# A change to a kernel

A Trainium2 kernel in raw Bass. Each change is traced through the code before it is run; then its result is given, and at the end why.

## The inputs

From the reference program:

~~~python
kernel_name = 'mk_lm_tower_d1_tok_ids512_r4_e1dd5a'
~~~

The reference program's inputs, by name, type and shape:

~~~text
x: int32 [16, 256]
L0_tok_pos_table: float32 [512, 128]
L0_tok_nest_table: float32 [16, 128]
L0_tok_seg_table: float32 [8, 128]
L0_tok_W: float32 [384, 128]
L0_attn_w_qkv: float32 [1536, 128]
L0_attn_w_out: float32 [128, 512]
L0_attn_b_out: float32 [128]
L0_attn_proj: float32 [64, 64]
L0_ffn_Wg: float32 [128, 8]
L0_ffn_bg: float32 [8]
L0_ffn_W1: float32 [8, 128, 512]
L0_ffn_b1: float32 [8, 512]
L0_ffn_W2: float32 [8, 512, 128]
L0_ffn_b2: float32 [8, 128]
~~~

## The kernel

This version passes the check below. Parts that the changes do not touch are left out, as marked.

~~~python
from contextlib import ExitStack
import concourse.bass as bass
from concourse import mybir
class Steps:
    def __init__(self, eng, sem):
        self.eng, self.sem, self.base, self.count = eng, sem, 0, 0
    def done(self, instruction):
        self.add(instruction)
        self.wait()
    def add(self, instruction):
        instruction.then_inc(self.sem, 1)
        self.count += 1
    def wait(self):
        self.eng.wait_ge(self.sem, self.base + self.count)
def span(start, size):
    return slice(start, start + size) if isinstance(start, int) else bass.ds(start, size)
def wait(eng, sem, count):
    if not isinstance(count, int) or count > 0:
        eng.wait_ge(sem, count)
def lm_tower_kernel(nc, x, pos_table, nest_table, seg_table, tok_w, w_qkv, w_out, b_out, proj,
# ... lines 21 to 28 left out
    AX = mybir.AxisListType
    B, S = x.shape
    P = 128
    D = tok_w.shape[1]
    SEQS = B
    TILES = B * S // P
    HEADS, DH = 8, 64
    HC = HEADS // 2
    HD = HEADS * DH
    NNEST, NSEG = nest_table.shape[0], seg_table.shape[0]
    E = w_gate.shape[1]
    FF = w_one.shape[2]
    FC = FF // P
    TOP = 2
# ... lines 43 to 45 left out
    TR = SLOT * PARTS
    CHOICES = TOP * B * S
    CAP = B * S + P
    FTILES = CHOICES // P + E
    EMPTY = E * CAP
    EMPTIES = FTILES - CHOICES // P
# ... lines 52 to 59 stand in the diff
        for p in range(-2, L0):
            body(p, p % 2, p // 2)
        start = step.base + step.count if step else 0
        with eng.Fori(0, (L1 - L0) // 2) as i:
            if step:
                step.base, step.count = start + i * per, 0
            for a in range(2):
                body(2 * i + L0 + a, a, i + L0 // 2)
            if step:
# ... lines 69 to 93 stand in the diff
            return ctx.enter_context(nc.sbuf_tensor(name, shape, dt))
        def pb(name, shape):
# ... lines 96 to 99 left out
        before = sb("before", [P, P], bf16)
        ones = sb("ones", [P, P], bf16)
        part_ones = sb("part_ones", [TR, P], bf16)
# ... lines 103 to 108 stand in the diff
        token_id = sb("token_id", [P, TILES])
        tile_id = sb("tile_id", [P, FTILES])
# ... lines 111 to 122 left out
        w1_all = sb("w1_all", [P, E, FF])
        w1_hi = sb("w1_hi", [P, E * FF], f32r)
        w1_lo = sb("w1_lo", [P, E * FF], f32r)
        w2_all = sb("w2_all", [P, FC, E, D])
        b1_all = sb("b1_all", [P, E * FF])
        b2_all = sb("b2_all", [P, E * D])
# ... lines 129 to 137 left out
        table = sb("table", [TR, 2, D], bf16)
# ... lines 139 to 147 left out
        seg_count = sb("seg_count", [B, S], i32)
        seg_int = sb("seg_int", [B, S], i32)
# ... lines 150 to 159 stand in the diff
        qk_max = sb("qk_max", [P, 2, HEADS])
        q_prime = sb("q_prime", [P, 2, HD])
        k_prime = sb("k_prime", [P, 2, HD])
# ... lines 163 to 176 stand in the diff
        top = sb("top", [P, 2, E])
        top_id = sb("top_id", [P, 2, E], u32)
# ... lines 179 to 182 left out
        chosen_at = sb("chosen_at", [P, 2, TOP, E])
        mask = sb("mask", [P, 2, E], bf16)
        denom = sb("denom", [P, 2])
# ... lines 186 to 188 left out
        row_id = sb("row_id", [P, 2, 2, TOP], i32)
# ... lines 190 to 199 left out
        tile_expert = sb("tile_expert", [P, FTILES], i32)
        tile_row = sb("tile_row", [P, FTILES], i32)
# ... lines 202 to 213 stand in the diff
        y_first = w1_all[:, :, :].rearrange("p e (t d) -> p (e t) d", d=D)
        y_second = b1_all[:, :].rearrange("p (t d) -> p t d", d=D)
        ps_q = pb("ps_q", [P, HD])
        ps_k = pb("ps_k", [P, HD])
# ... lines 218 to 220 left out
        ps_oy = pb("ps_oy", [P, HD])
        ps_ln = pb("ps_ln", [P, HD])
        ps_ctx = ps_vc[:, 0:HC * (DH + 1)].rearrange("p (c d) -> p c d", c=HC)
        ps_slot, ps_up, ps_hT, ps_y = ps_ln, ps_q, ps_qT, (ps_oy, ps_vc)
        ids_dram = nc.dram_tensor("ids_dram", [2, B, S], bf16)
        slots_dram = nc.dram_tensor("slots_dram", [SLOTS, ROW], f32)
# ... lines 227 to 237 left out
        s_vec = sem("vector_chain")
# ... lines 239 to 250 left out
        s_h = sem("h_ready")
        s_mom, s_rstd = sem("moments_ready"), sem("rstd_ready")
        s_xhat = sem("xhat_ready")
        s_xT = sem("xT_done")
        s_xh, s_xl = sem("xT_hi_ready"), sem("xT_lo_ready")
        s_q, s_k, s_v = sem("q_done"), sem("k_done"), sem("v_done")
        s_qs, s_ks = sem("q_shifted"), sem("k_shifted")
        s_qp, s_kp, s_vo = sem("q_prime_ready"), sem("k_prime_ready"), sem("v_ready")
        s_c, s_cr = sem("context_done"), sem("context_ready")
        s_qT, s_qTr = sem("qT_done"), sem("qT_ready")
        s_o, s_or = sem("out_done"), sem("heads_out_ready")
        s_oT, s_oTr = sem("oT_done"), sem("oT_ready")
        s_y, s_h2 = sem("y_done"), sem("h2_ready")
        s_mom2, s_rstd2 = sem("moments2_ready"), sem("rstd2_ready")
        s_xhat2 = sem("xhat2_ready")
        s_x2T, s_x2Tr = sem("x2T_done"), sem("x2T_ready")
        s_lg, s_lgr = sem("logits_done"), sem("logits_read")
        s_below, s_exps = sem("logits_below_top"), sem("gate_exps_ready")
        s_mask = sem("mask_ready")
        s_rank, s_rankr = sem("ranks_done"), sem("ranks_read")
        s_id = sem("row_ids_ready")
        s_slots = [sem(f"rows_in_slots{a}") for a in range(2)]
        s_w1h, s_w1l = sem("w1_hi_ready"), sem("w1_lo_ready")
# ... lines 274 to 276 left out
        s_slot = [sem(f"slot_rows_in{a}") for a in range(RING)]
# ... lines 278 to 280 left out
        s_down, s_yb = sem("down_done"), sem("y_biased_ready")
        s_meta, s_yr = sem("slot_weights_ready"), sem("y_ready")
        s_placed = [sem(f"y_in_dram{a}") for a in range(RING)]
        s_back = [sem(f"y_in{c}") for c in range(TILES // Y_TILES)]
        s_tot = sem("total_ready")
# ... lines 286 to 289 left out
        def _(sp):
# ... lines 291 to 312 left out
            sp.dma_start(w1_all[:, :, :], w_one.rearrange("e d f -> d e f")).then_inc(s_w1, 16)
# ... lines 314 to 317 left out
            for e in range(E):
                sp.dma_start(w2_all[:, :, e, :], w_two[e, :, :].rearrange("(c p) d -> p c d", p=P)).then_inc(s_ffn_w, 16)
            sp.wait_ge(s_const, 1)
            sp.dma_start(slots_dram[EMPTY:SLOTS, :].rearrange("(n p) r -> p n r", p=P), empty_rows[:, :, :])\
                .then_inc(s_empty, 16)
            sp.wait_ge(s_tiles, 1)
            for e in range(E):
                at = sp.value_load(pad_at[0:1, e:e + 1], min_val=0, max_val=EMPTY - P)
                sp.dma_start(slots_dram[bass.ds(at, P), :], pad_rows[:, e, :]).then_inc(s_pad, 16)
            sp.wait_ge(s_pad, 16 * E)
# ... lines 328 to 340 stand in the diff
                at = c * Y_TILES * P
                for k, dst in enumerate((y_first, y_second)):
# ... lines 343 to 346 left out
        def _(pool):
# ... lines 348 to 352 left out
            step.done(nc.gpsimd.memset(ident[:, :], 0.0))
            nc.gpsimd.affine_select(out=ident[:, :], in_=ident[:, :], compare_op=ALU.not_equal, fill=1.0, base=0,
# ... lines 355 to 360 stand in the diff
            step.done(nc.gpsimd.memset(part_ones[:, :], 0.0))
            for r in range(PARTS):
# ... lines 363 to 384 left out
            nc.gpsimd.iota(empty_rows[:, :, D + E:ROW], [[P, EMPTIES], [0, E]], base=CHOICES + E * P,
                           channel_multiplier=1, allow_small_or_imprecise_dtypes=True).then_inc(s_const, 1)
# ... lines 387 to 411 stand in the diff
                    nc.gpsimd.indirect_dma_start(
                        y_dram[:, :], bass.IndirectOffsetOnAxis(place[:, a, :], 0),
                        y[:, a, :], None).then_inc(s_placed[a], 16)
            slot_tiles(pool, place_y, step, RING)
        @block.scalar
        def _(act):
# ... lines 418 to 422 left out
            nc.scalar.activation(rows_T[:, :], ps_q[:, 0:2 * P + 2 * TR], ACT.Copy).then_inc(s_t1c, 1)
            act.wait_ge(s_t1, 2)
            nc.scalar.activation(proj_T[:, :], ps_k[:, 0:P], ACT.Copy).then_inc(s_t1c, 1)
            act.wait_ge(s_t1, 3)
            nc.scalar.activation(out_w[:, :, :], ps_qT[:, :], ACT.Copy).then_inc(s_hi, 1)
            act.wait_ge(s_t1, 4)
            nc.scalar.activation(qkv_hi[:, 2, :], ps_vc[:, :], ACT.Copy).then_inc(s_hi, 1)
# ... lines 430 to 440 left out
            def k_exp(t, a):
                act.wait_ge(s_ks, t + 1)
                nc.scalar.activation(k_prime[:, a, :], k_prime[:, a, :], ACT.Exp).then_inc(s_kp, 1)
            def v_copy(t, a):
                act.wait_ge(s_v, t + 1)
                wait(act, s_c, t - 1)
                nc.scalar.activation(v_ones[:, a, :, 0:DH], ps_vc[:, :].rearrange("p (h d) -> p h d", h=HEADS),
                                     ACT.Copy).then_inc(s_vo, 1)
            def qT_copy(t, a):
                act.wait_ge(s_qT, t + 1)
                wait(act, s_o, t - 1)
                nc.scalar.activation(qT[:, a, :, :], ps_qT[:, :], ACT.Copy).then_inc(s_qTr, 1)
            def context_copy(t, a):
                act.wait_ge(s_c, t + 1)
                nc.scalar.activation(context[0:DH, a, :, 0, :], ps_ctx[0:DH], ACT.Copy)
                nc.scalar.activation(context[DH:P, a, :, 1, :], ps_ctx[DH:P], ACT.Copy).then_inc(s_cr, 1)
            def oT_copy(t, a):
                act.wait_ge(s_oT, t + 1)
                nc.scalar.activation(oT[:, a, :, :], ps_oy[:, :], ACT.Copy).then_inc(s_oTr, 1)
            def x2T_copy(p, a):
# ... lines 461 to 497 stand in the diff
                    nc.scalar.activation(sT_hi[:, a % 2, :], ps_slot[:, 0:P], ACT.Copy).then_inc(s_sh, 1)
                if live(n, FTILES):
                    act.wait_ge(s_hT, n + 1)
                    wait(act, s_down, n - 1)
                    nc.scalar.activation(hT[:, a % 2, :, :], ps_hT[:, :], ACT.Relu).then_inc(s_hTr, 1)
                if live(n - 1, FTILES):
                    b = (a - 1) % RING
                    act.wait_ge(s_yb, n)
                    if live(n - 1 - RING, FTILES):
                        act.wait_ge(s_placed[b], 16 * (i if b == a - 1 else i - 1))
                    nc.scalar.activation(y[:, b, :], y_biased[:, b % 2, :], ACT.Copy,
                                         scale=slot_w[:, b, :]).then_inc(s_yr, 1)
            slot_tiles(act, slot_tile)
            for c in range(TILES // Y_TILES):
                act.wait_ge(s_tot, c + 1)
# ... lines 513 to 517 left out
        def _(dve):
# ... lines 519 to 558 left out
            nc.vector.tensor_tensor(qkv_lo[:, 1, :], ps_out[:, 1, :], qkv_hi[:, 1, :].bitcast(f32),
                                    ALU.subtract).then_inc(s_wTc, 1)
            def hot(p, a):
# ... lines 562 to 570 stand in the diff
                    last = nc.vector.bn_aggr(mom[:, a, j, :], st[:, j, :])
# ... lines 572 to 596 stand in the diff
                                        ALU.subtract).then_inc(out_sem, 1)
            def divide(t, a):
                dve.wait_ge(s_o, t + 1)
                heads = ps_out[:, :, 0:HC * (DH + 1)].rearrange("p r (c d) -> p r c d", c=HC)
                step.done(nc.vector.tensor_scalar(d_sum[:, :].rearrange("p (r c) -> p r c", r=2), heads[:, :, :, DH],
                                                  D_EPS, None, ALU.add))
                step.done(nc.vector.reciprocal(d_inv[:, :], d_sum[:, :]))
                nc.vector.tensor_tensor(
# ... lines 605 to 624 stand in the diff
                nc.vector.tensor_tensor(below[:, :, :], top[:, :, :], top[:, :, 0:1].to_broadcast([P, 2, E]),
                                        ALU.subtract).then_inc(s_below, 1)
                for j in range(2):
                    last = nc.vector.max_index(top_id[:, j, :], top[:, j, :], logits[:, j, :])
                step.done(last)
                step.done(nc.vector.tensor_tensor(
                    chosen[:, :, :, :], expert_id[:, None, None, :].to_broadcast([P, 2, TOP, E]),
# ... lines 632 to 637 stand in the diff
                                                         ALU.mult, ALU.add))
                step.done(nc.vector.tensor_scalar(denom[:, :], denom[:, :], 1.0, None, ALU.add))
                step.done(nc.vector.reciprocal(weight[:, :, 0], denom[:, :]))
                step.done(nc.vector.tensor_tensor(weight[:, :, 1], weight[:, :, 0], exps[:, :, 1], ALU.mult))
                step.done(nc.vector.tensor_tensor(chosen_w[:, :, :, :], chosen[:, :, :, :],
                                                  weight[:, :, :, None].to_broadcast([P, 2, TOP, E]), ALU.mult))
# ... lines 644 to 650 stand in the diff
                                                  next_row[:, None, :].to_broadcast([P, 2, E]), ALU.add))
                nc.vector.tensor_tensor(next_row[:, :], ps_ln[:, 2 * E:3 * E], next_row[:, :], ALU.add)\
# ... lines 653 to 704 stand in the diff
            sequences(dve, step, sequence, 42)
            step.done(nc.vector.tensor_tensor(rows_used[:, :], next_row[:, :], expert_at[:, 0:E], ALU.subtract))
# ... lines 707 to 720 left out
            nc.vector.scalar_tensor_tensor(tile_row[:, :], tile_id[:, :], float(P), first_f[:, :], ALU.mult, ALU.add)
            nc.vector.tensor_scalar(tile_expert[:, :], expert_f[:, :], float(E - 1), None, ALU.min)
# ... lines 723 to 755 stand in the diff
            pe.wait_ge(s_emb_w, 16 * EMB_DMAS)
            idn = ident[:, :]
# ... lines 758 to 760 left out
            nc.tensor.transpose(ps_q[:, 2 * P + TR:2 * P + 2 * TR], seg_rows[:, :], ident[0:TR, 0:TR]).then_inc(s_t1, 1)
            pe.wait_ge(s_att_w, 16 * ATT_DMAS)
            nc.tensor.transpose(ps_k[:, 0:P], proj_diag[:, :], idn).then_inc(s_t1, 1)
# ... lines 764 to 784 left out
            pe.wait_ge(s_hi, 4)
            pe.wait_ge(s_const, 1)
# ... lines 787 to 799 stand in the diff
            def product(n, ps, a, j, out_sem):
                for m, (w, xt) in enumerate(((qkv_hi, xT_hi), (qkv_lo, xT_hi), (qkv_hi, xT_lo))):
                    last = nc.tensor.matmul(ps[:, :], xt[:, a, j * P:j * P + P], w[:, n, :], start=(m == 0), stop=(m == 2))
                last.then_inc(out_sem, 1)
            def q_product(t, p, a, j):
                pe.wait_ge(s_xl, p + 1)
                wait(pe, s_qs, t)
                product(0, ps_q, a, j, s_q)
            def k_product(t, a, j):
                wait(pe, s_ks, t)
                product(1, ps_k, a, j, s_k)
            def v_product(t, a, j):
                wait(pe, s_cr, t)
                product(2, ps_vc, a, j, s_v)
            def q_transpose(t, a):
                pe.wait_ge(s_qp, t + 1)
                wait(pe, s_qTr, t)
# ... lines 817 to 827 left out
            def out_product(t, a):
                pe.wait_ge(s_cr, t + 1)
                pe.wait_ge(s_qTr, t + 1)
                wait(pe, s_or, t)
                for c in range(HC):
                    at = c % 2 * 2 * (DH + 1)
# ... lines 834 to 836 left out
            def o_transpose(t, a):
                pe.wait_ge(s_or, t + 1)
                wait(pe, s_h2, t)
                for c in range(HC):
                    last = nc.tensor.transpose(ps_oy[:, c * P:c * P + P], heads_out[:, a, c * P:c * P + P], idn)
                last.then_inc(s_oT, 1)
            def y_product(t, a):
                pe.wait_ge(s_oTr, t + 1)
                nc.tensor.matmul(ps_oy[:, 0:D], part_ones[:, :], table[:, 1, :], start=True, stop=False)
                for c in range(HC):
                    last = nc.tensor.matmul(ps_oy[:, 0:D], oT[:, a, c, :], out_w[:, c, :], start=False, stop=(c == HC - 1))
# ... lines 848 to 866 stand in the diff
                nc.tensor.matmul(ps_ln[:, 2 * E:3 * E], ones[:, :], mask[:, 0, :], start=True, stop=False)
                nc.tensor.matmul(ps_ln[:, 2 * E:3 * E], ones[:, :], mask[:, 1, :], start=False, stop=True)\
                    .then_inc(s_rank, 1)
            def sequence(p, a, half):
                for j in range(2):
                    t = 2 * p + j
                    np_, na, nj = (p, a, 1) if j == 0 else (p + 1, 1 - a, 0)
# ... lines 874 to 913 stand in the diff
                    wait(pe, s_sl, n + 2)
                    nc.tensor.transpose(ps_slot[:, 0:P], slot_rows[:, b, 0:D], idn).then_inc(s_sT, 1)
                if live(n, FTILES):
                    pe.wait_ge(s_hid, n + 1)
                    wait(pe, s_hTr, n)
                    for c in range(FC):
# ... lines 920 to 942 stand in the diff
_OUT = (16, 256, 128)
# ... lines 944 to 958 left out
~~~

## The check

Each version is built for the chip and then run in the instruction-level simulator with its race detector on. The run must end, and the outputs must be finite and agree with the reference within bounds. A version can fail by a data race, a semaphore race, a deadlock, NaN or inf, wrong values, a read of memory that it has not written, or a refusal by the build. The simulator fills memory that was never written with NaN and refuses most reads of bytes that still belong to an earlier tile.

## Change 1, to the kernel above

~~~diff
--- before.py
+++ after.py
@@ -52,8 +52,9 @@
     SLOTS = EMPTY + EMPTIES * P
     ROW = D + 2 * E
     PLACES = CHOICES + E * P + EMPTIES * P
-    L0, L1 = 2, SEQS - 2
-    RING = 4
+    L0, L1 = 4, SEQS - 2
+    AHEAD = 5
+    RING = 6
     def live(n, count=SEQS):
         return not isinstance(n, int) or 0 <= n < count
     def sequences(eng, step, body, per=None):
@@ -69,25 +70,30 @@
                 assert step.count == per, step.count
         if step:
             step.base, step.count = start + per * ((L1 - L0) // 2), 0
-        for p in range(L1, SEQS + 2):
+        for p in range(L1, SEQS + 3):
             body(p, p % 2, p // 2)
-    def slot_tiles(eng, body, step=None, per=None):
-        for n in range(-2, 0):
-            body(n, n % RING, n // RING)
-        for n in range(RING):
-            body(n, n, 0)
+    def slot_tiles(eng, body, step=None, per=None, table=None, top=E - 1, ahead=0):
+        def load(first, number):
+            return {k: eng.value_load(table[0:1, span(first + ahead + k, 1)], min_val=0, max_val=top)
+                    for k in range(number + 1) if table is not None and live(first + ahead + k, FTILES)}
+        values = load(0, RING)
+        for n in range(-2, RING):
+            body(n, n % RING, n // RING, values.get(n), values.get(n + 1))
         start = step.base + step.count if step else 0
         with eng.Fori(1, FTILES // RING - 1) as i:
+            values = load(i * RING, RING)
             if step:
                 step.base, step.count = start + (i - 1) * per, 0
             for a in range(RING):
-                body(i * RING + a, a, i)
+                body(i * RING + a, a, i, values[a] if values else None, values[a + 1] if values else None)
             if step:
                 assert step.count == per, step.count
         if step:
             step.base, step.count = start + per * (FTILES // RING - 2), 0
-        for n in range(FTILES - RING, FTILES + 2):
-            body(n, n % RING, n // RING)
+        first = FTILES - RING
+        values = load(first, RING)
+        for n in range(first, FTILES + 2):
+            body(n, n % RING, n // RING, values.get(n - first), values.get(n - first + 1))
     ctx = ExitStack()
     with ctx:
         def sb(name, shape, dt=f32):
@@ -103,6 +109,7 @@
         minus_half = sb("minus_half", [P, 2])
         ln_eps = sb("ln_eps", [P, 2])
         spare = sb("spare", [P, 2])
+        zero = sb("zero", [P, 2])
         table_id = sb("table_id", [TR, 1])
         expert_id = sb("expert_id", [P, E])
         expert_at = sb("expert_at", [P, E + 1])
@@ -150,10 +157,10 @@
         segments = sb("segments", [B, S], bf16)
         row_of = sb("row_of", [TR, B * S], bf16)
         one_hot = sb("one_hot", [TR, 2, S], bf16)
-        h = sb("h", [P, 2, 2, D])
         stats = sb("stats", [P, 2, 6])
         moments = sb("moments", [P, 2, 2, 2])
         rstd = sb("rstd", [P, 2, 2])
+        shift = sb("shift", [P, 2, 2])
         xhat = sb("xhat", [P, 2, 2, D])
         xT_hi = sb("xT_hi", [P, 2, S], f32r)
         xT_lo = sb("xT_lo", [P, 2, S], f32r)
@@ -163,14 +170,15 @@
         v_ones = sb("v_ones", [P, 2, HEADS, DH + 1])
         context = sb("context", [P, 2, HC, 2, DH + 1])
         qT = sb("qT", [P, 2, HC, P])
+        d_sum = sb("d_sum", [P, HEADS])
         d_inv = sb("d_inv", [P, HEADS])
-        d_sum = sb("d_sum", [P, HEADS])
         heads_out = sb("heads_out", [P, 2, HD])
         oT = sb("oT", [P, 2, HC, P])
-        h2 = sb("h2", [P, TILES, D])
+        h = sb("h", [P, TILES, D])
         stats2 = sb("stats2", [P, 2, 6])
         moments2 = sb("moments2", [P, 2, 2, 2])
         rstd2 = sb("rstd2", [P, 2, 2])
+        shift2 = sb("shift2", [P, 2, 2])
         rows = sb("rows", [P, 2, 2, ROW])
         x2T = sb("x2T", [P, 2, S])
         logits = sb("logits", [P, 2, E])
@@ -202,12 +210,12 @@
         pad_at = sb("pad_at", [P, E], i32)
         spent = qkv_rows[:, :, :].rearrange("p a c -> p (a c)")
         slot_rows = spent[:, 0:RING * ROW].rearrange("p (a r) -> p a r", a=RING)
-        y = spent[:, RING * ROW:RING * (ROW + D)].rearrange("p (a d) -> p a d", a=RING)
+        y = heads_out[:, :, :].rearrange("p a c -> p (a c)")[:, 0:RING * D].rearrange("p (a d) -> p a d", a=RING)
         sT_hi = sb("sT_hi", [P, 2, P], f32r)
         sT_lo = sb("sT_lo", [P, 2, P], f32r)
         hidden = q_prime[:, :, :]
         hT = k_prime[:, :, :].rearrange("p a (c t) -> p a c t", c=FC)
-        y_biased = spent[:, RING * (ROW + D):RING * (ROW + D) + 2 * D].rearrange("p (a d) -> p a d", a=2)
+        y_biased = spent[:, RING * ROW:RING * ROW + 2 * D].rearrange("p (a d) -> p a d", a=2)
         slot_w = sb("slot_w", [P, RING, 1])
         place = sb("place", [P, RING, 1], i32)
         Y_TILES = 8
@@ -328,13 +336,18 @@
             sp.wait_ge(s_empty, 16)
             for a in range(2):
                 sp.wait_ge(s_slots[a], 16 * 2 * TOP * SEQS // 2)
-            def load_slots(n, a, i):
-                if live(n + 2, FTILES):
-                    b = (a + 2) % RING
-                    wait(sp, s_yr, n + 2 - RING + 1)
-                    at = sp.value_load(tile_row[0:1, span(n + 2, 1)], min_val=0, max_val=SLOTS - P)
+            def load_slots(n, at):
+                sp.dma_start(slot_rows[:, n % RING, :], slots_dram[bass.ds(at, P), :]).then_inc(s_slot[n % RING], 16)
+            for n in range(AHEAD - 2):
+                load_slots(n, sp.value_load(tile_row[0:1, n:n + 1], min_val=0, max_val=SLOTS - P))
+            def load_ahead(n, a, i, at, after):
+                if live(n + AHEAD, FTILES):
+                    b = (a + AHEAD) % RING
+                    wait(sp, s_yb, n + AHEAD - RING + 1)
+                    if at is None:
+                        at = sp.value_load(tile_row[0:1, n + AHEAD:n + AHEAD + 1], min_val=0, max_val=SLOTS - P)
                     sp.dma_start(slot_rows[:, b, :], slots_dram[bass.ds(at, P), :]).then_inc(s_slot[b], 16)
-            slot_tiles(sp, load_slots)
+            slot_tiles(sp, load_ahead, table=tile_row, top=SLOTS - P, ahead=AHEAD)
             for a in range(RING):
                 sp.wait_ge(s_placed[a], 16 * FTILES // RING)
             for c in range(TILES // Y_TILES):
@@ -355,6 +368,7 @@
                                     pattern=[[-1, P]], channel_multiplier=1).then_inc(s_ident, 1)
             nc.gpsimd.memset(minus_half[:, :], -0.5)
             nc.gpsimd.memset(ln_eps[:, :], LN_EPS)
+            nc.gpsimd.memset(zero[:, :], 0.0)
             for r in range(PARTS):
                 step.done(nc.gpsimd.iota(table_id[SLOT * r:SLOT * r + SLOT, :], [[0, 1]], base=0, channel_multiplier=1,
                                          allow_small_or_imprecise_dtypes=True))
@@ -387,25 +401,34 @@
             def take_wait():
                 step.wait()
                 step.add(nc.gpsimd.tensor_tensor(spare[:, :], minus_half[:, :], ln_eps[:, :], ALU.add))
-            def one_over_std(p, a, mom, rs, mom_sem, out_sem):
+            def scale_and_shift(p, a, mom, rs, sh, mom_sem, out_sem):
                 pool.wait_ge(mom_sem, p + 1)
                 step.done(nc.gpsimd.tensor_tensor(rs[:, a, :], mom[:, a, :, 1], ln_eps[:, :], ALU.add))
-                nc.gpsimd.tensor_tensor(rs[:, a, :], rs[:, a, :], minus_half[:, :], ALU.pow).then_inc(out_sem, 1)
+                step.done(nc.gpsimd.tensor_tensor(rs[:, a, :], rs[:, a, :], minus_half[:, :], ALU.pow))
+                step.done(nc.gpsimd.tensor_tensor(sh[:, a, :], mom[:, a, :, 0], rs[:, a, :], ALU.mult))
+                nc.gpsimd.tensor_tensor(sh[:, a, :], zero[:, :], sh[:, a, :], ALU.subtract).then_inc(out_sem, 1)
+            def scatter(p, a):
+                pool.wait_ge(s_id, p + 1)
+                take_wait()
+                for j in range(2):
+                    for k in range(TOP):
+                        nc.gpsimd.indirect_dma_start(
+                            slots_dram[:, :], bass.IndirectOffsetOnAxis(row_id[:, a, j, k:k + 1], 0),
+                            rows[:, a, j, :], None).then_inc(s_slots[a], 16)
             def sequence(p, a, half):
-                if live(p + 1):
-                    one_over_std(p + 1, 1 - a, moments, rstd, s_mom, s_rstd)
+                if live(p):
+                    pool.wait_ge(s_w1h, p + 1)
+                    at = span(p * (E * FF // SEQS), E * FF // SEQS)
+                    nc.gpsimd.tensor_tensor(w1_lo[:, at], w1_all[:, :, :].rearrange("p e f -> p (e f)")[:, at],
+                                            w1_hi[:, at].bitcast(f32), ALU.subtract).then_inc(s_w1l, 1)
+                if live(p - 3):
+                    scatter(p - 3, 1 - a)
+                if live(p + 2):
+                    scale_and_shift(p + 2, a, moments, rstd, shift, s_mom, s_rstd)
                 if live(p - 1):
-                    one_over_std(p - 1, 1 - a, moments2, rstd2, s_mom2, s_rstd2)
-                if live(p - 2):
-                    pool.wait_ge(s_id, p - 1)
-                    take_wait()
-                    for j in range(2):
-                        for k in range(TOP):
-                            nc.gpsimd.indirect_dma_start(
-                                slots_dram[:, :], bass.IndirectOffsetOnAxis(row_id[:, a, j, k:k + 1], 0),
-                                rows[:, a, j, :], None).then_inc(s_slots[a], 16)
-            sequences(pool, step, sequence, 6)
-            def place_y(n, a, i):
+                    scale_and_shift(p - 1, 1 - a, moments2, rstd2, shift2, s_mom2, s_rstd2)
+            sequences(pool, step, sequence, 14)
+            def place_y(n, a, i, here, after):
                 if live(n, FTILES):
                     pool.wait_ge(s_yr, n + 1)
                     take_wait()
@@ -461,37 +484,49 @@
                 act.wait_ge(s_x2T, p + 1)
                 nc.scalar.activation(x2T[:, a, :], ps_ln[:, 0:S], ACT.Copy).then_inc(s_x2Tr, 1)
             def w1_high(p):
-                nc.scalar.activation(w1_hi[:, span(p * (E * FF // SEQS), E * FF // SEQS)],
-                                     w1_all[:, :, :].rearrange("p e f -> p (e f)")
-                                     [:, span(p * (E * FF // SEQS), E * FF // SEQS)], ACT.Copy).then_inc(s_w1h, 1)
+                at = span(p * (E * FF // SEQS), E * FF // SEQS)
+                nc.scalar.activation(w1_hi[:, at], w1_all[:, :, :].rearrange("p e f -> p (e f)")[:, at],
+                                     ACT.Copy).then_inc(s_w1h, 1)
+            def normalize(p, a, rs, sh, dst, rstd_sem, out_sem):
+                act.wait_ge(rstd_sem, p + 1)
+                for k in range(2):
+                    last = nc.scalar.activation(dst(k), h[:, span(2 * p + k, 1), :].rearrange("p o d -> p (o d)"),
+                                                ACT.Identity, bias=sh[:, a, k:k + 1], scale=rs[:, a, k:k + 1])
+                last.then_inc(out_sem, 1)
             def sequence(p, a, half):
                 for j in range(2):
                     t = 2 * p + j
+                    if j == 1 and live(p - 2):
+                        x2T_copy(p - 2, a)
                     if live(p):
                         context_copy(t, j)
+                    if live(t - 1, TILES):
+                        oT_copy(t - 1, 1 - j)
+                    if j == 0 and live(p + 1):
+                        wait(act, s_xT, p)
+                        normalize(p + 1, 1 - a, rstd, shift, lambda k: xhat[:, 1 - a, k, :], s_rstd, s_xhat)
                     if live(t + 1, TILES):
                         q_exp(t + 1, 1 - j)
                     if j == 0 and live(p + 1):
                         xT_high(p + 1, 1 - a)
+                    if j == 0 and live(p - 2):
+                        wait(act, s_slots[a], 16 * 2 * TOP * (half - 1))
+                        normalize(p - 2, a, rstd2, shift2, lambda k: rows[:, a, k, 0:D], s_rstd2, s_xhat2)
                     if live(t + 1, TILES):
                         k_exp(t + 1, 1 - j)
-                    if j == 1 and live(p - 1):
-                        x2T_copy(p - 1, 1 - a)
                     if live(t + 1, TILES):
                         v_copy(t + 1, 1 - j)
-                    if live(p):
-                        oT_copy(t, j)
                     if live(t + 1, TILES):
                         qT_copy(t + 1, 1 - j)
-                    if j == 0 and live(p):
+                    if j == 1 and live(p):
                         w1_high(p)
-                    if j == 1 and live(p - 1):
-                        act.wait_ge(s_below, p)
+                    if j == 1 and live(p - 2):
+                        act.wait_ge(s_below, p - 1)
                         nc.scalar.activation(exps[:, :, :], below[:, :, :], ACT.Exp).then_inc(s_exps, 1)
             act.wait_ge(s_ctx0, 3)
             act.wait_ge(s_w1, 16)
             sequences(act, None, sequence)
-            def slot_tile(n, a, i):
+            def slot_tile(n, a, i, here, after):
                 if live(n + 2, FTILES):
                     act.wait_ge(s_sT, n + 3)
                     wait(act, s_up, n + 1)
@@ -562,9 +597,9 @@
                 wait(dve, s_emb, p - 1)
                 nc.vector.tensor_scalar(one_hot[:, a, :], row_of[:, span(p * S, S)], table_id[:, 0:1], None,
                                         ALU.is_equal).then_inc(s_hot, 1)
-            def stats_of(src, st):
-                for j in range(2):
-                    last = nc.vector.bn_stats(st[:, j, :], src(j))
+            def stats_of(p, st):
+                for j in range(2):
+                    last = nc.vector.bn_stats(st[:, j, :], h[:, span(2 * p + j, 1), :].rearrange("p o d -> p (o d)"))
                 step.add(last)
             def moments_of(a, st, mom, out_sem):
                 for j in range(2):
@@ -572,25 +607,19 @@
                 last.then_inc(out_sem, 1)
             def embed(p, a):
                 dve.wait_ge(s_emb, p + 1)
-                wait(dve, s_h2, 2 * p - 2)
-                nc.vector.tensor_tensor(h[:, a, :, :], ps_ln[:, 0:S].rearrange("p (a d) -> p a d", a=2),
+                nc.vector.tensor_tensor(h[:, span(2 * p, 2), :], ps_ln[:, 0:S].rearrange("p (a d) -> p a d", a=2),
                                         pos_part[:, :, :], ALU.add).then_inc(s_h, 1)
-                dve.wait_ge(s_h, p + 1)
-                stats_of(lambda j: h[:, a, j, :], stats)
-            def normalize(p, a, src, mom, rs, dst, rstd_sem, out_sem):
-                dve.wait_ge(rstd_sem, p + 1)
-                for j in range(2):
-                    last = nc.vector.tensor_scalar(dst(j), src(j), mom[:, a, j, 0:1], rs[:, a, j:j + 1],
-                                                   ALU.subtract, ALU.mult)
-                last.then_inc(out_sem, 1)
             def xT_low(p, a):
                 dve.wait_ge(s_xh, p + 1)
                 nc.vector.tensor_tensor(xT_lo[:, a, :], ps_ln[:, 0:S], xT_hi[:, a, :].bitcast(f32),
                                         ALU.subtract).then_inc(s_xl, 1)
-            def shift(t, a, ps, dst, n, done_sem, free_sem, out_sem):
+            def shift_by_max(t, a, ps, dst, n, done_sem, free_sem, out_sem, between=None):
                 heads = ps[:, :].rearrange("p (h f) -> p h f", h=HEADS)
                 dve.wait_ge(done_sem, t + 1)
-                step.done(nc.vector.tensor_reduce(qk_max[:, n, :], heads, AX.X, ALU.max))
+                step.add(nc.vector.tensor_reduce(qk_max[:, n, :], heads, AX.X, ALU.max))
+                if between:
+                    between()
+                step.wait()
                 wait(dve, free_sem, t - 1)
                 nc.vector.tensor_tensor(dst[:, a, :].rearrange("p (h f) -> p h f", h=HEADS), heads,
                                         qk_max[:, n, :, None].to_broadcast([P, HEADS, DH]),
@@ -605,20 +634,15 @@
                     heads_out[:, a, :].rearrange("p (r c d) -> p r c d", r=2, c=HC), heads[:, :, :, 0:DH],
                     d_inv[:, :].rearrange("p (r c) -> p r c", r=2)[:, :, :, None].to_broadcast([P, 2, HC, DH]),
                     ALU.mult).then_inc(s_or, 1)
-            def residual(t, a, j):
+            def residual(t):
                 dve.wait_ge(s_y, t + 1)
-                nc.vector.tensor_tensor(h2[:, span(t, 1), :].rearrange("p o d -> p (o d)"), ps_oy[:, 0:D],
-                                        h[:, a, j, :], ALU.add).then_inc(s_h2, 1)
-            def w1_low(p):
-                dve.wait_ge(s_w1h, p + 1)
-                at = span(p * (E * FF // SEQS), E * FF // SEQS)
-                nc.vector.tensor_tensor(w1_lo[:, at], w1_all[:, :, :].rearrange("p e f -> p (e f)")[:, at],
-                                        w1_hi[:, at].bitcast(f32), ALU.subtract).then_inc(s_w1l, 1)
+                at = h[:, span(t, 1), :].rearrange("p o d -> p (o d)")
+                nc.vector.tensor_tensor(at, ps_oy[:, 0:D], at, ALU.add).then_inc(s_h2, 1)
             def read_logits(p):
                 dve.wait_ge(s_lg, p + 1)
                 nc.vector.tensor_tensor(logits[:, :, :], ps_ln[:, 0:2 * E].rearrange("p (j e) -> p j e", j=2),
                                         gate_b[:, None, :].to_broadcast([P, 2, E]), ALU.add).then_inc(s_lgr, 1)
-            def choose(p, a):
+            def choose(p):
                 for j in range(2):
                     last = nc.vector.max(top[:, j, :], logits[:, j, :])
                 step.done(last)
@@ -632,6 +656,7 @@
                     top_id[:, :, 0:TOP, None].to_broadcast([P, 2, TOP, E]), ALU.is_equal))
                 nc.vector.tensor_tensor(mask[:, :, :], chosen[:, :, 0, :], chosen[:, :, 1, :], ALU.add)\
                     .then_inc(s_mask, 1)
+            def weigh(p, a):
                 dve.wait_ge(s_exps, p + 1)
                 step.done(nc.vector.tensor_reduce(denom[:, :], exps[:, :, :], AX.X, ALU.add))
                 step.done(nc.vector.scalar_tensor_tensor(denom[:, :], denom[:, :], TOP_EPS, exps[:, :, 1],
@@ -644,7 +669,7 @@
                 nc.vector.tensor_tensor(rows[:, a, :, D:D + E], chosen_w[:, :, 0, :], chosen_w[:, :, 1, :], ALU.add)
                 nc.vector.scalar_tensor_tensor(rows[:, a, :, D + E:ROW], chosen[:, :, 1, :], float(B * S),
                                                token_id[:, span(2 * p, 2), None].to_broadcast([P, 2, E]),
-                                               ALU.mult, ALU.add)
+                                               ALU.mult, ALU.add).then_inc(s_id, 1)
             def give_rows(p, a):
                 dve.wait_ge(s_rank, p + 1)
                 step.done(nc.vector.tensor_tensor(row_at[:, :, :], ps_ln[:, 0:2 * E].rearrange("p (j e) -> p j e", j=2),
@@ -653,52 +678,49 @@
                     .then_inc(s_rankr, 1)
                 step.done(nc.vector.tensor_tensor(chosen_at[:, :, :, :], chosen[:, :, :, :],
                                                   row_at[:, :, None, :].to_broadcast([P, 2, TOP, E]), ALU.mult))
-                nc.vector.tensor_reduce(row_id[:, a, :, :], chosen_at[:, :, :, :], AX.X, ALU.max).then_inc(s_id, 1)
+                nc.vector.tensor_reduce(row_id[:, a, :, :], chosen_at[:, :, :, :], AX.X, ALU.max)
             def sequence(p, a, half):
                 for j in range(2):
                     t = 2 * p + j
                     more = live(t + 1, TILES)
+                    if live(t - 2, TILES):
+                        residual(t - 2)
+                    if j == 1 and live(p + 2):
+                        embed(p + 2, a)
+                    if j == 0 and live(p - 3):
+                        give_rows(p - 3, 1 - a)
+                        weigh(p - 3, 1 - a)
+                    if j == 1 and live(p - 1):
+                        dve.wait_ge(s_h2, 2 * p)
+                    if j == 1 and live(p + 2):
+                        dve.wait_ge(s_h, p + 3)
+                    def statistics():
+                        if j == 1 and live(p - 1):
+                            stats_of(p - 1, stats2)
+                        if j == 1 and live(p + 2):
+                            stats_of(p + 2, stats)
+                    if more:
+                        shift_by_max(t + 1, 1 - j, ps_q, q_prime, 0, s_q, s_qT, s_qs, statistics)
+                    elif j == 1:
+                        statistics()
+                        step.wait()
+                    if j == 1 and live(p + 2):
+                        moments_of(a, stats, moments, s_mom)
+                    if j == 1 and live(p - 1):
+                        moments_of(1 - a, stats2, moments2, s_mom2)
+                    if more:
+                        shift_by_max(t + 1, 1 - j, ps_k, k_prime, 1, s_k, s_c, s_ks)
+                    if j == 1 and live(p - 2):
+                        read_logits(p - 2)
+                        dve.wait_ge(s_lgr, p - 1)
                     if j == 0 and live(p + 1):
-                        embed(p + 1, 1 - a)
-                    if j == 0 and live(p - 1):
-                        dve.wait_ge(s_h2, 2 * p)
-                        stats_of(lambda k: h2[:, span(2 * p - 2 + k, 1), :].rearrange("p o d -> p (o d)"), stats2)
-                    if more:
-                        shift(t + 1, 1 - j, ps_q, q_prime, 0, s_q, s_qT, s_qs)
-                    elif j == 0:
-                        step.wait()
-                    if j == 0 and live(p + 1):
-                        moments_of(1 - a, stats, moments, s_mom)
-                    if j == 0 and live(p - 1):
-                        moments_of(1 - a, stats2, moments2, s_mom2)
+                        xT_low(p + 1, 1 - a)
                     if live(p):
                         divide(t, j)
-                    if j == 0 and live(p - 2):
-                        give_rows(p - 2, a)
-                    if j == 0 and live(p + 1):
-                        normalize(p + 1, 1 - a, lambda k: h[:, 1 - a, k, :], moments, rstd,
-                                  lambda k: xhat[:, 1 - a, k, :], s_rstd, s_xhat)
-                    if more:
-                        shift(t + 1, 1 - j, ps_k, k_prime, 1, s_k, s_c, s_ks)
-                    if j == 0 and live(p + 1):
-                        xT_low(p + 1, 1 - a)
-                    if j == 0 and live(p - 1):
-                        wait(dve, s_slots[1 - a], 16 * 2 * TOP * (half - 1 if a == 0 else half))
-                        normalize(p - 1, 1 - a, lambda k: h2[:, span(2 * p - 2 + k, 1), :].rearrange("p o d -> p (o d)"),
-                                  moments2, rstd2, lambda k: rows[:, 1 - a, k, 0:D], s_rstd2, s_xhat2)
                     if j == 0 and live(p + 2):
                         hot(p + 2, a)
-                    if j == 1 and live(p - 1):
-                        read_logits(p - 1)
-                        dve.wait_ge(s_lgr, p)
-                    if live(p):
-                        residual(t, a, j)
-                    elif j == 1 and live(p - 1):
-                        step.done(nc.vector.tensor_copy(denom[:, :], logits[:, :, 0]))
-                    if j == 0 and live(p):
-                        w1_low(p)
-                    if j == 1 and live(p - 1):
-                        choose(p - 1, 1 - a)
+                    if j == 1 and live(p - 2):
+                        choose(p - 2)
             dve.wait_ge(s_row, 16 * 2 * PARTS)
             dve.wait_ge(s_gate_w, 16 * GATE_DMAS)
             dve.wait_ge(s_const, 1)
@@ -723,33 +745,31 @@
             nc.vector.tensor_copy(pad_at[:, :], next_row[:, :]).then_inc(s_tiles, 1)
             dve.wait_ge(s_tiles, 1)
             dve.wait_ge(s_ffn_w, 16 * (E + 2))
-            def slot_tile(n, a, i):
+            def slot_tile(n, a, i, here, after):
                 if live(n + 2, FTILES):
                     dve.wait_ge(s_sh, n + 3)
                     nc.vector.tensor_tensor(sT_lo[:, a % 2, :], ps_slot[:, 0:P], sT_hi[:, a % 2, :].bitcast(f32),
                                             ALU.subtract).then_inc(s_sl, 1)
                 if live(n + 1, FTILES):
-                    e = dve.value_load(tile_expert[0:1, span(n + 1, 1)], min_val=0, max_val=E - 1)
                     dve.wait_ge(s_up, n + 2)
                     wait(dve, s_hT, n)
-                    nc.vector.tensor_tensor(hidden[:, (a + 1) % 2, :], ps_up[:, :], b1_all[:, bass.ds(e * FF, FF)],
+                    nc.vector.tensor_tensor(hidden[:, (a + 1) % 2, :], ps_up[:, :], b1_all[:, bass.ds(after * FF, FF)],
                                             ALU.add).then_inc(s_hid, 1)
                 if live(n, FTILES):
-                    e = dve.value_load(tile_expert[0:1, span(n, 1)], min_val=0, max_val=E - 1)
                     dve.wait_ge(s_down, n + 1)
                     wait(dve, s_yr, n - 1)
                     if live(n - RING, FTILES):
                         dve.wait_ge(s_placed[a], 16 * i)
-                    nc.vector.tensor_copy(slot_w[:, a, :], slot_rows[:, a, bass.ds(e + D, 1)])
-                    nc.vector.tensor_copy(place[:, a, :], slot_rows[:, a, bass.ds(e + (D + E), 1)])
-                    nc.vector.tensor_tensor(y_biased[:, a % 2, :], ps_y[a % 2][:, 0:D], b2_all[:, bass.ds(e * D, D)],
+                    nc.vector.tensor_copy(slot_w[:, a, :], slot_rows[:, a, bass.ds(here + D, 1)])
+                    nc.vector.tensor_copy(place[:, a, :], slot_rows[:, a, bass.ds(here + (D + E), 1)])
+                    nc.vector.tensor_tensor(y_biased[:, a % 2, :], ps_y[a % 2][:, 0:D], b2_all[:, bass.ds(here * D, D)],
                                             ALU.add).then_inc(s_yb, 1)
-            slot_tiles(dve, slot_tile)
+            slot_tiles(dve, slot_tile, table=tile_expert)
             for c in range(TILES // Y_TILES):
                 at = slice(c * Y_TILES, c * Y_TILES + Y_TILES)
                 dve.wait_ge(s_back[c], 16 * TOP)
                 step.done(nc.vector.tensor_tensor(y_first[:, at, :], y_first[:, at, :], y_second[:, at, :], ALU.add))
-                nc.vector.tensor_tensor(y_first[:, at, :], y_first[:, at, :], h2[:, at, :], ALU.add).then_inc(s_tot, 1)
+                nc.vector.tensor_tensor(y_first[:, at, :], y_first[:, at, :], h[:, at, :], ALU.add).then_inc(s_tot, 1)
         @block.tensor
         def _(pe):
             pe.wait_ge(s_ident, 1)
@@ -787,13 +807,17 @@
             pe.wait_ge(s_gate_w, 16 * GATE_DMAS)
             def embed(p, a):
                 pe.wait_ge(s_hot, p + 1)
-                wait(pe, s_lgr, p - 2)
+                wait(pe, s_x2Tr, p - 3)
                 for j in range(2):
                     last = nc.tensor.matmul(ps_ln[:, j * D:j * D + D], one_hot[:, a, j * P:j * P + P], table[:, 0, :],
                                             start=True, stop=True)
                 last.then_inc(s_emb, 1)
             def x_transpose(p, a):
                 pe.wait_ge(s_xhat, p + 1)
+                if live(p - 4):
+                    pe.wait_ge(s_rankr, p - 3)
+                else:
+                    pe.wait_ge(s_h, p + 1)
                 for j in range(2):
                     last = nc.tensor.transpose(ps_ln[:, j * P:j * P + P], xhat[:, a, j, :], idn)
                 last.then_inc(s_xT, 1)
@@ -848,19 +872,23 @@
                 last.then_inc(s_y, 1)
             def x2_transpose(p, a):
                 pe.wait_ge(s_xhat2, p + 1)
+                if live(p + 3):
+                    pe.wait_ge(s_xl, p + 4)
+                else:
+                    pe.wait_ge(s_rankr, p)
                 for j in range(2):
                     last = nc.tensor.transpose(ps_ln[:, j * P:j * P + P], rows[:, a, j, 0:D], idn)
                 last.then_inc(s_x2T, 1)
             def gate_product(p, a):
                 pe.wait_ge(s_x2Tr, p + 1)
+                if live(p + 4):
+                    pe.wait_ge(s_h, p + 5)
                 for j in range(2):
                     last = nc.tensor.matmul(ps_ln[:, j * E:j * E + E], x2T[:, a, j * P:j * P + P], gate_w[:, :],
                                             start=True, stop=True)
                 last.then_inc(s_lg, 1)
             def rank_product(p):
                 pe.wait_ge(s_mask, p + 1)
-                if live(p + 3):
-                    pe.wait_ge(s_h, p + 4)
                 nc.tensor.matmul(ps_ln[:, 0:E], before[:, :], mask[:, 0, :], start=True, stop=True)
                 nc.tensor.matmul(ps_ln[:, E:2 * E], before[:, :], mask[:, 1, :], start=True, stop=False)
                 nc.tensor.matmul(ps_ln[:, E:2 * E], ones[:, :], mask[:, 0, :], start=False, stop=True)
@@ -874,40 +902,33 @@
                     more = live(t + 1, TILES)
                     if live(p):
                         context_product(t, j)
+                    if j == 0 and live(p - 3):
+                        rank_product(p - 3)
+                    if j == 1 and live(p + 2):
+                        embed(p + 2, a)
+                    if live(t - 1, TILES):
+                        o_transpose(t - 1, 1 - j)
                     if more:
                         q_product(t + 1, np_, na, nj)
+                        k_product(t + 1, na, nj)
+                    if j == 0 and live(p + 1):
+                        x_transpose(p + 1, 1 - a)
+                    if j == 1 and live(p - 2):
+                        gate_product(p - 2, a)
                     if live(p):
                         out_product(t, j)
-                    if j == 0 and live(p - 2):
-                        rank_product(p - 2)
-                    if more:
-                        k_product(t + 1, na, nj)
-                    if j == 0 and live(p + 1):
-                        wait(pe, s_rankr, p - 1)
-                        x_transpose(p + 1, 1 - a)
-                    if j == 1 and live(p - 1):
-                        if live(p + 1):
-                            pe.wait_ge(s_xl, p + 2)
-                        else:
-                            pe.wait_ge(s_rankr, p - 1)
-                        x2_transpose(p - 1, 1 - a)
                     if more:
                         v_product(t + 1, na, nj)
-                    if live(p):
-                        o_transpose(t, j)
-                    if more:
                         q_transpose(t + 1, 1 - j)
-                    if j == 1 and live(p - 1):
-                        gate_product(p - 1, 1 - a)
-                    if live(p):
-                        y_product(t, j)
-                    if j == 1 and live(p + 2):
-                        embed(p + 2, a)
+                    if live(t - 1, TILES):
+                        y_product(t - 1, 1 - j)
+                    if j == 0 and live(p - 2):
+                        x2_transpose(p - 2, a)
             sequences(pe, None, sequence)
             pe.wait_ge(s_tiles, 1)
             pe.wait_ge(s_w1l, SEQS)
             pe.wait_ge(s_ffn_w, 16 * (E + 2))
-            def slot_tile(n, a, i):
+            def slot_tile(n, a, i, here, after):
                 if live(n + 2, FTILES):
                     b = (a + 2) % RING
                     pe.wait_ge(s_slot[b], 16 * (i + 1 if b == a + 2 else i + 2))
@@ -920,23 +941,21 @@
                         last = nc.tensor.transpose(ps_hT[:, c * P:c * P + P], hidden[:, a % 2, c * P:c * P + P], idn)
                     last.then_inc(s_hT, 1)
                 if live(n + 1, FTILES):
-                    e = pe.value_load(tile_expert[0:1, span(n + 1, 1)], min_val=0, max_val=E - 1)
                     pe.wait_ge(s_sl, n + 2)
                     wait(pe, s_hid, n + 1)
                     for m, (w, st) in enumerate(((w1_hi, sT_hi), (w1_lo, sT_hi), (w1_hi, sT_lo))):
-                        last = nc.tensor.matmul(ps_up[:, :], st[:, (a + 1) % 2, :], w[:, bass.ds(e * FF, FF)],
+                        last = nc.tensor.matmul(ps_up[:, :], st[:, (a + 1) % 2, :], w[:, bass.ds(after * FF, FF)],
                                                 start=(m == 0), stop=(m == 2))
                     last.then_inc(s_up, 1)
                 if live(n, FTILES):
-                    e = pe.value_load(tile_expert[0:1, span(n, 1)], min_val=0, max_val=E - 1)
                     pe.wait_ge(s_hTr, n + 1)
                     wait(pe, s_yb, n - 1)
                     for c in range(FC):
                         last = nc.tensor.matmul(ps_y[a % 2][:, 0:D], hT[:, a % 2, c, :],
-                                                w2_all[:, c, :, :].rearrange("p e d -> p (e d)")[:, bass.ds(e * D, D)],
+                                                w2_all[:, c, :, :].rearrange("p e d -> p (e d)")[:, bass.ds(here * D, D)],
                                                 start=(c == 0), stop=(c == FC - 1))
                     last.then_inc(s_down, 1)
-            slot_tiles(pe, slot_tile)
+            slot_tiles(pe, slot_tile, table=tile_expert)
 _INS = ['x', 'L0_tok_pos_table', 'L0_tok_nest_table', 'L0_tok_seg_table', 'L0_tok_W', 'L0_attn_w_qkv',
         'L0_attn_w_out', 'L0_attn_b_out', 'L0_attn_proj', 'L0_ffn_Wg', 'L0_ffn_bg', 'L0_ffn_W1', 'L0_ffn_b1',
         'L0_ffn_W2', 'L0_ffn_b2']
~~~

### Trace

1. The hunks in order.
- `L0` 2→4, `AHEAD = 5`, `RING` 4→6; the tail runs to `SEQS + 3`.
- `slot_tiles` preloads `tile_expert`/`tile_row` values and passes `here`/`after`.
- SBUF: `zero`, `shift`, `shift2` added; small `h` dropped; `h2` becomes `h [P,TILES,D]`; `y` moves into `heads_out`; `y_biased` moves within `spent`.
- SP loads slots five tiles ahead, gated by `s_yb`.
- Pool makes scale and shift, takes over `w1_lo`, scatters `p - 3`, 14 steps.
- ACT normalizes with `Identity`; `oT_copy`, `x2T_copy` and the exps move.
- DVE: `residual(t - 2)`, `embed(p + 2)`, statistics inside `shift_by_max`, `choose`/`weigh` split, `s_id` moved.
- PE: reordered use of `ps_ln`, with new waits.

2. Sizes. `_OUT` gives 16, 256, 128, so SEQS=16, TILES=32. `max` into `top[:, j, :]` points to E=8; `hidden` over `q_prime` gives FF=512, FC=4. CHOICES=8192, FTILES=72, divisible by 6. `Fori(0, 5)` covers p=4..13, heads are p=-2..3, tails p=14..18. The deepest stage is `p - 3`, and 18-3=15, so the last sequence drains. In the loop p-3≥1 and p+2≤15, so symbolic `live` is truthful. The dropped `h` frees 2048 bytes; additions are tens of bytes.

3. Step counts. Pool per body: `take_wait` 1, two `scale_and_shift` of 3, hence 7, and 14 per pair. DVE j=0: `give_rows` 2, `weigh` 6, two shifts 2, `divide` 2 = 12. j=1: shifts 2, `stats_of` 2, `divide` 2, `choose` 3 = 9. Together 21, 42 per pair. Both asserts hold.

4. Does every `ps_ln` writer wait for the previous reader? The PE order is rank(p-3), x_transpose(p+1), x2_transpose(p-2), embed(p+2), gate(p-2), then rank(p-2).
- x_transpose(p+1) waits `s_rankr` ≥ p-2, which is rank(p-3) read.
- x2_transpose(p-2) waits `s_xl` ≥ p+2, which is xT_low(p+1); xT_low itself waited for `s_xh`.
- embed(p+2) waits `s_x2Tr` ≥ p-1, which is x2T_copy(p-2).
- gate(p-2) waits `s_h` ≥ p+3, which is embed(p+2).
- rank(p-2) needs `s_mask` from `choose`, after `read_logits`.
The bank rule of the Trainium skill's PSUM page (two engines on one bank and quadrant collide, even at different bytes) is met in the steady state.

5. Head of the same chain. At p=-1, embed(1) follows x_transpose(0), yet `wait(pe, s_x2Tr, p - 3)` is empty. Is xT_low(0) ordered? `pe.wait_ge(s_hot, 2)` needs hot(1), which DVE issues at p=-1, j=0 after xT_low(0), in FIFO. The same holds for embed(2) and embed(3). For p<3, x_transpose(p+1) takes the `s_h` branch: at p=2, `s_h` ≥ 4 covers embed(3). At p=3 it waits `s_rankr` ≥ 1, rank(0), and gate(0) has already waited `s_h` ≥ 5.

6. Tail. p=14: x2_transpose(12) has live(15) and waits `s_xl` ≥ 16. p=15: x2_transpose(13) waits `s_rankr` ≥ 13, rank(12), issued earlier in that body. gate(12) at p=14 has no embed before it, and `s_x2Tr` ≥ 13 covers the bank. p=17 runs rank(14), x2_transpose(15), gate(15); p=18 runs rank(15). All close.

7. A cycle between engines? Pool's scale(p+1), body p-1, first needs w1_high(p-1), near the end of ACT body p-1. ACT needs scale(p+1) only in body p. ACT's rows normalize(p-2) needs scatter(p-4) and scale2(p-2), both Pool body p-1. w1_high(p) comes before the exps, so Pool is not held by `s_below`. PE o_transpose(2p-1) needs `s_h2` ≥ 2p-1, from residual(2p-2), first in DVE body p, whose y_product(2p-2) ends PE body p-1. embed(p+2) needs hot(p+2), after divide(2p), after out_product(2p), earlier on PE. ACT's final `s_below` ≥ p-1 needs choose(p-2), after divide(2p+1), whose out_product needs only context_copy(2p+1) and qT_copy(2p+1) from ACT. No cycle.

8. Reuse of `rows`. normalize(p-2) writes slot a while scatter(p-4) reads it. The wait is 64·(half-1); scatters of that parity through p-4 number half-1, each 4 DMAs of 16. At p=4 it is 64, at p=2 skipped. The full count satisfies the Trainium skill's DMA page, which says only the complete increment means all data moved. `weigh` and `give_rows` follow `s_rank`, which descends from `s_xhat2`, so they too are behind that wait. `s_id` now sits on the last DVE write; `row_id` comes earlier in the FIFO.

9. `chosen`, `exps`, `mask`, `below`. choose(p-2) writes them at body p; give_rows and weigh read at body p+1, j=0, before choose(p-1). The next `exps` write waits `s_below` after that weigh; the next `below` write follows weigh's `s_exps` wait; the next `mask` write follows `s_rank`. Ordered.

10. Moments, `rstd`, `shift`. Pool waits `s_mom` ≥ p+3 before overwriting slot a. DVE sets it after `s_emb` ≥ p+3, and PE's embed(p+2) follows x_transpose(p), which waited `s_xhat`: ACT's reads are over. The `2` set orders likewise; in the tail, residual(29) at p=15 waits y_product(29), after x2_transpose(12). Pool waits after each dependent step, and `zero` is memset before later waited setup steps. `xhat` reuse waits `s_xT` ≥ p.

11. Arithmetic. ACT computes h·rstd + (0 - mean·rstd), which is the old (h-mean)·rstd. Bias and scale are [P,1] operands, as the Trainium skill's ScalarE page provides. The in-place residual writes tile t after `s_y`, a descendant of that tile's xhat. stats2 waits `s_h2` ≥ 2p, tiles 2p-2 and 2p-1. In `shift_by_max`, `step.wait()` covers both the reduction and `bn_stats` before `moments_of`; without `more`, the j=1 branch waits.

12. Does moving out_product and o_transpose break a buffer? divide(t) writes `heads_out[j]` after out_product(t), issued after o_transpose(t-1), hence after t-2. oT_copy(t-1) follows y_product(t-3). o_transpose(t-1) waits `s_h2` ≥ t-1, so `ps_oy` is free. v_product(t+1) waits `s_cr` ≥ t+1 on the bank shared with `ps_ctx`.

13. `w1_lo` on Pool reads only SBUF, as its memory rule demands, and waits `s_w1h`. 16 pieces of 256 cover 4096, and PE waits 16. The Trainium skill does not say whether Pool may write f32r; no printed line forbids it.

14. Preloads. The head holds k=0..6: n=-1 gets `after`=value 0, n=5 gets value 6. In the loop SP's largest index is 60+5+6=71. In the tail first=66 and SP has only tile 71, for n=66. For n=-2,-1 the None branch loads tiles 3 and 4; tiles 0..2 were sent before. Every tile is loaded once.

15. Rings. Loading tile n+5 reuses tile n-1's slot and waits `s_yb` ≥ n, by which time DVE copied weight and place, and PE transposed. PE at n=-2: a=4, i=-1, b=0, target 16·1, correct. DVE at tile n waits `s_placed[a]` ≥ 16i, exactly the earlier tiles of that slot. ACT at n=6 has target 0 for first use of slot 5. Final counts are 16·12=192. `spent` now needs 864+256=1120, below the old 1344; `y` needs 768 of 1024, written after the last o_transpose.

16. The riskiest access is embed(1)..embed(3) over `ps_ln` in the head, closed by `pe.wait_ge(s_hot, p + 1)` with hot after xT_low on DVE. No fault was found. What remains is the f32r write on Pool and lines left out. The forecast is a pass.

Verdict before the run: it passes the check (chance of passing: 85 in 100).

### Result

The version passed the check.

## Why change 1 passed

A near version failed with a data race:

~~~text
RaceCondition: Single-core race (core 0)
READ(rows) without proper synchronization with prior op WRITE(rows) which is DVE instruction #736, but this READ is only synchronized with DVE instructions through #729. The current op is SDMA packets on SWDGE queue 0 (qPoolDynamic) engines 0,1,2,3,4,5,6,7,8,9,10,11,12,13,14,15 (#52 on engine 0).
Prior Instruction I-2692 : DVE TensorTensor wait:S[vector_chain]>=335 out=[dt.float32@rows_set+416:[[576, 128], [144, 2], [1, 8]]] in=[dt.float32@chosen_w_set:[[32, 128], [16, 2], [1, 8]], dt.float32@chosen_w_set+8:[[32, 128], [16, 2], [1, 8]]] op=AluOpType.add 
[cut]
~~~

From that version to this one:

~~~diff
--- before.py
+++ after.py
@@ -670,5 +670,5 @@
                 nc.vector.scalar_tensor_tensor(rows[:, a, :, D + E:ROW], chosen[:, :, 1, :], float(B * S),
                                                token_id[:, span(2 * p, 2), None].to_broadcast([P, 2, E]),
-                                               ALU.mult, ALU.add)
+                                               ALU.mult, ALU.add).then_inc(s_id, 1)
             def give_rows(p, a):
                 dve.wait_ge(s_rank, p + 1)
@@ -679,5 +679,5 @@
                 step.done(nc.vector.tensor_tensor(chosen_at[:, :, :, :], chosen[:, :, :, :],
                                                   row_at[:, :, None, :].to_broadcast([P, 2, TOP, E]), ALU.mult))
-                nc.vector.tensor_reduce(row_id[:, a, :, :], chosen_at[:, :, :, :], AX.X, ALU.max).then_inc(s_id, 1)
+                nc.vector.tensor_reduce(row_id[:, a, :, :], chosen_at[:, :, :, :], AX.X, ALU.max)
             def sequence(p, a, half):
                 for j in range(2):
~~~

The easiest place to break was the release of `rows` to Pool's scatter. Change 1 calls `give_rows(p - 3, 1 - a)` and then `weigh(p - 3, 1 - a)`. So the gate weights and places are now written after `row_id`. `scatter` waits `pool.wait_ge(s_id, p + 1)`, then sends all of `rows[:, a, j, :]`. The increment now sits on the last DVE write of `weigh`, the one to `rows[:, a, :, D + E:ROW]`. Its completion covers the earlier writes in the strict FIFO DVE queue, `row_id` included.

In the near version `s_id` was on the `row_id` reduction. Its message names a write at `rows_set+416`: 416 = 288 + 128, which is slot 1, column D, so `rows[:, a, :, D:D+E]`. That write is DVE #736, while the scatter was ordered only through #729. Seven instructions separate them: the six `step.done` ones of `weigh`, then this write. So #729 is likely the reduction that carried `s_id`.

The rule comes from the message and the code: a DMA must be synchronized with every write to its source, here by a wait that covers the last one. In the earlier kernel the reduction came after `choose` had written these columns, so the old placement was enough there.

On a chip. No chip run of this version is shown, and a pass in the simulator leaves that open.

The trace in hindsight. The forecast was right. Step 8 decided it: "`s_id` now sits on the last DVE write; `row_id` comes earlier in the FIFO". It did not say that leaving it on the reduction would race, and step 16 named the early `embed` calls as the riskiest access instead.

Step 7, "needs only context_copy(2p+1) and qT_copy(2p+1) from ACT", is false. In PE's order `gate_product(p - 2, a)` stands before that `out_product` and waits `s_x2Tr`, set by ACT's `x2T_copy(p - 2, a)`. That copy precedes the exps on ACT, so there is still no cycle.

Step 9, "choose(p-2) writes them", is false for `exps`: ACT writes it with `ACT.Exp`.

The pass settles for the checker step 13's doubt about Pool writing f32r, and that the left-out lines fit.

To carry over. When a change moves writes of a DMA's source rows after the instruction that carries the release semaphore, check that the increment moves to the last of those writes.
